# A change to a kernel

A Trainium2 kernel in raw Bass. Each change is traced through the code before it is run; then its result is given, and at the end why.

## The kernel

This version passes the check below.

~~~python
from contextlib import ExitStack
import concourse.bass as bass
from concourse import mybir
F32 = mybir.dt.float32
F16 = mybir.dt.float16
I32 = mybir.dt.int32
U16 = mybir.dt.uint16
U32 = mybir.dt.uint32
ALU = mybir.AluOpType
ACT = mybir.ActivationFunctionType
AX = mybir.AxisListType
MAX = bass.bass_isa.ReduceOp.max
P = 128
G = 4
R = 32
N = 512
LO_UP = 2.0 ** 11
H_EXP = 14
W_EXP = 12
INTER_EXP = -13
LEAST = 2.0 ** -100
EXP_BITS = 0x7F800000
GELU_C = 0.7978845608028654
GELU_A = 0.044715
CODE_MASK = 0x8E00
CODE_EXP = 14
def build(nc, x, itok, cond_w, gate_q, gate_s, up_q, up_s, down_q, down_s, out):
    B, C, H = x.shape
    SAMPLES, _, D = cond_w.shape
    MLP = gate_q.shape[0]
    TOK = B * D
    TG = TOK // N
    TT = TOK // P
    TPG = N // P
    KC = H // P
    SC = MLP // (2 * P)
    BG = 2 * G * KC
    BLK = 3 * BG
    PIECES = 6
    PB = BLK // PIECES
    PW = PB * R
    RING = TT // TPG
    HP = R // 2
    assert C == 64 and D == 64 and BG == 2 * H // R and TG == 4 and SC % 2 == 0
    ctx = ExitStack()
    with ctx:
        def sb(name, shape, dt):
            return ctx.enter_context(nc.sbuf_tensor(name, shape, dt))
        def sem(name):
            return ctx.enter_context(nc.semaphore(name))
        acc = sb("acc", [P, TT, H], F32)
        h_hi = sb("h_hi", [P, KC, TOK], F16)
        h_lo = sb("h_lo", [P, KC, TOK], F16)
        w_hi = sb("w_hi", [P, 2 * BLK, R], F16)
        w_lo = sb("w_lo", [P, 2 * BLK, R], F16)
        w_down_small = sb("w_down_small", [P, 2 * BG, R], F16)
        inter_hi = sb("inter_hi", [P, 2, 2, N], F16)
        inter_lo = sb("inter_lo", [P, 2, 2, N], F16)
        packed = sb("packed", [P, 2 * BLK, HP], I32)
        scales = sb("scales", [P, 2 * BLK], F32)
        shifted = sb("shifted", [P, 2, PB * HP], I32)
        codes = sb("codes", [P, 2, PB * HP], U16)
        w_row = sb("w_row", [P, PW], F32)
        w_col = sb("w_col", [P, PW], F32)
        scale_now = sb("scale_now", [P, PB], F32)
        poly = sb("poly", [P, 2, N], F32)
        tanh = sb("tanh", [P, 2, N], F32)
        inter = sb("inter", [P, 2, N], F32)
        x_col = sb("x_col", [P, RING, 2, H], F32)
        h_full = sb("h_full", [P, KC, TOK], F32)
        all_scales = sb("all_scales", [P, 3, MLP * (H // R) // P], F32)
        w_max = sb("w_max", [P, 3], F32)
        w_top = sb("w_top", [P, 3], F32)
        w_factor = sb("w_factor", [P, 3], F32)
        h_max = sb("h_max", [P, TT // 2], F32)
        h_most = sb("h_most", [P, 1], F32)
        h_top = sb("h_top", [P, 1], F32)
        h_factor = sb("h_factor", [P, 1], F32)
        gate_unit = sb("gate_unit", [P, 1], F32)
        down_unit = sb("down_unit", [P, 1], F32)
        h_square = sb("h_square", [P, 1], F32)
        w_product = sb("w_product", [P, 1], F32)
        mix = sb("mix", [P, TT, D], F32)
        who = sb("who", [P, B], I32)
        held = sb("held", [P, B], I32)
        chan = sb("chan", [P, TT], I32)
        row = sb("row", [P, TT], U32)
        bank = ctx.enter_context(nc.psum_tensor("bank", [P, 8, N], F32))
        gate_ps = [bank[:, 0, :], bank[:, 2, :]]
        up_ps = [bank[:, 1, :], bank[:, 3, :]]
        x_loaded = [sem(f"x_loaded{t}") for t in range(TG)]
        who_loaded = sem("who_loaded")
        chan_made = sem("chan_made")
        who_held = sem("who_held")
        row_made = sem("row_made")
        scales_loaded = sem("scales_loaded")
        w_max_done = sem("w_max_done")
        w_top_done = sem("w_top_done")
        w_power_done = sem("w_power_done")
        w_factor_done = sem("w_factor_done")
        h_full_done = sem("h_full_done")
        h_max_done = sem("h_max_done")
        h_most_done = sem("h_most_done")
        h_top_done = sem("h_top_done")
        h_power_done = sem("h_power_done")
        h_factor_done = sem("h_factor_done")
        unit_done = sem("unit_done")
        units_ready = sem("units_ready")
        w_small_done = sem("w_small_done")
        mix_loaded = [sem(f"mix_loaded{t}") for t in range(TG)]
        packed_loaded = [[sem(f"packed_loaded{p}{k}") for k in range(3)] for p in range(2)]
        x_turned = sem("x_turned")
        h_ready = sem("h_ready")
        h_hi_done = sem("h_hi_done")
        h_lo_done = sem("h_lo_done")
        shift_done = sem("shift_done")
        codes_done = sem("codes_done")
        scale_done = sem("scale_done")
        w_row_done = sem("w_row_done")
        w_col_done = sem("w_col_done")
        w_hi_done = sem("w_hi_done")
        w_lo_done = sem("w_lo_done")
        gate_ready = sem("gate_ready")
        up_ready = sem("up_ready")
        square_done = sem("square_done")
        poly_done = sem("poly_done")
        arg_done = sem("arg_done")
        tanh_done = sem("tanh_done")
        gelu_done = sem("gelu_done")
        inter_done = sem("inter_done")
        inter_hi_done = sem("inter_hi_done")
        inter_lo_done = sem("inter_lo_done")
        down_ready = sem("down_ready")
        acc_done = sem("acc_done")
        stored = sem("stored")
        x_tok = x.rearrange("(t b) c h -> t (b c) h", b=P // C)
        out_tok = out.rearrange("(t b) c h -> t (b c) h", b=P // C)
        LOADS = 2 * G
        def steps(eng, step):
            step(0, 0, 0, first=True)
            step(0, 0, 1, second=True)
            with eng.Fori(0, 2) as j:
                step(0, 1, j)
            with eng.Fori(1, SC // 2 - 1) as s:
                with eng.Fori(0, 2) as j:
                    step(s, 0, j)
                with eng.Fori(0, 2) as j:
                    step(s, 1, j)
            with eng.Fori(0, 2) as j:
                step(SC // 2 - 1, 0, j)
            with eng.Fori(0, 2) as j:
                step(SC // 2 - 1, 1, j, last=True)
        def number(s, par, j, q):
            return s * (2 * TG) + j * 2 + (par * TG + q)
        GATE, UP, DOWN = range(3)
        def stored_piece(t, slot, kind, half):
            if kind == DOWN:
                return t.rearrange("p (s n h o m) w -> p s n h o (m w)", s=2, n=3, h=2, o=1)[:, slot, kind, half]
            return t.rearrange("p (s n g c k) w -> p s n c g (k w)", s=2, n=3, c=2, k=KC)[:, slot, kind, half]
        def weight_piece(t, slot, kind, half):
            if kind == DOWN:
                return t.rearrange("p (s n h a k) r -> p s n h a k r", s=2, n=3, h=2, k=KC)[:, slot, kind, half]
            return t.rearrange("p (s n c k g) r -> p s n c g k r", s=2, n=3, c=2, k=KC)[:, slot, kind, half]
        def in_blocks(t):
            return t.rearrange("p (a k r) -> p a k r", k=KC, r=R)
        def piece(s, par, j, kind):
            return s * (2 * PIECES) + j * 3 + (par * PIECES + kind), par % 2, kind, j
        FIRST = [(0, 0, GATE, 0), (1, 0, UP, 0), (2, 0, GATE, 1), (3, 0, UP, 1),
                 (4, 0, DOWN, 0), (5, 0, DOWN, 1)]
        block = ctx.enter_context(nc.Block())
        @block.sync
        def _(sp):
            sp.dma_start(who[:, :], itok.rearrange("(o b) -> o b", o=1).to_broadcast([P, B])
                         ).then_inc(who_loaded, 16)
            def load(sc, par, kind):
                words, scale = ((gate_q, gate_s), (up_q, up_s), (down_q, down_s))[kind]
                rows = bass.ds(sc * (2 * P), 2 * P)
                blocks = slice(par * BLK + kind * BG, par * BLK + (kind + 1) * BG)
                run = 2 if kind == DOWN else KC
                for g in range(G):
                    to = slice(g * R, (g + 1) * R)
                    if kind == DOWN:
                        w_from = words[:, bass.ds(sc * (2 * G * HP) + g * 2 * HP, 2 * HP)]
                        s_from = scale[:, bass.ds(sc * (2 * G) + g * 2, 2)]
                    else:
                        w_from = words[rows, g * KC * HP:(g + 1) * KC * HP]
                        s_from = scale[rows, g * KC:(g + 1) * KC]
                    sp.dma_start(packed[to, blocks, :].rearrange("r (b k) w -> r b (k w)", k=run),
                                 w_from.rearrange("(b r) w -> r b w", r=R)).then_inc(packed_loaded[par][kind], 16)
                    sp.dma_start(scales[to, blocks].rearrange("r (b k) -> r b k", k=run),
                                 s_from.rearrange("(b r) k -> r b k", r=R)).then_inc(packed_loaded[par][kind], 16)
            def load_x(t):
                sp.dma_start(acc[:, t * TPG:(t + 1) * TPG, :],
                             x_tok[t * TPG:(t + 1) * TPG].rearrange("t p h -> p t h")
                             ).then_inc(x_loaded[t], 16)
            load_x(0)
            load(0, 0, GATE)
            load_x(1)
            load(0, 0, UP)
            load_x(2)
            load_x(3)
            load(0, 0, DOWN)
            for kind in (GATE, UP, DOWN):
                load(1, 1, kind)
            with sp.Fori(1, SC // 2) as s:
                for par in range(2):
                    sp.wait_ge(w_row_done, s * (2 * PIECES) - (1 - par) * PIECES)
                    for kind in (GATE, UP, DOWN):
                        load(s * 2 + par, par, kind)
            for t in range(TT):
                sp.wait_ge(acc_done, (SC - 1) * TT + t + 1)
                sp.dma_start(out_tok[t], acc[:, t, :]).then_inc(stored, 16)
            sp.wait_ge(stored, 16 * TT)
        @block.gpsimd
        def _(pool):
            for b in range(P // C):
                nc.gpsimd.iota(chan[b * C:(b + 1) * C, :], [[0, TT]], base=0,
                               channel_multiplier=1).then_inc(chan_made, 1)
            for kind, scale in enumerate((gate_s, up_s, down_s)):
                pool.dma_start(all_scales[:, kind, :],
                               scale.rearrange("(p n) k -> p (n k)", p=P)).then_inc(scales_loaded, 16)
            pool.wait_ge(row_made, 2)
            def gather(t):
                pool.indirect_dma_start(
                    out=mix[:, t, :], out_offset=None,
                    in_=cond_w.rearrange("s c d -> (s c) d"),
                    in_offset=bass.IndirectOffsetOnAxis(ap=row[:, t:t + 1], axis=0)
                ).then_inc(mix_loaded[t // TPG], 16)
            def weights_lo(n, slot, kind, half):
                pool.wait_ge(w_hi_done, n + 1)
                nc.gpsimd.tensor_tensor(weight_piece(w_lo, slot, kind, half), in_blocks(w_col[:, :]),
                                        weight_piece(w_hi, slot, kind, half),
                                        ALU.subtract).then_inc(w_lo_done, 1)
            for t in range(TPG):
                gather(t)
            pool.wait_ge(w_max_done, 1)
            pool.partition_all_reduce(w_top[:, :], w_max[:, :], P, MAX).then_inc(w_top_done, 1)
            for t in range(TPG, TT):
                gather(t)
            for p in FIRST[:4]:
                weights_lo(*p)
            pool.wait_ge(h_most_done, 1)
            pool.partition_all_reduce(h_top[:, :], h_most[:, :], P, MAX).then_inc(h_top_done, 1)
            for p in FIRST[4:]:
                weights_lo(*p)
            def step(s, par, j, first=False, second=False, last=False):
                if not last:
                    for kind in (GATE, UP, DOWN):
                        weights_lo(*piece(s, par + 1, j, kind))
            steps(pool, step)
        @block.scalar
        def _(act):
            def turn_x(pair):
                act.wait_ge(x_loaded[pair // 2], 16)
                if pair >= RING:
                    act.wait_ge(h_ready, pair - RING + 1)
                for i in range(2):
                    nc.scalar.activation(
                        x_col[:, pair % RING, i, :].rearrange("p (k g r) -> p g k r", k=KC, r=R),
                        acc[:, pair * 2 + i, :].rearrange("p (g k r) -> p g k r", k=KC, r=R),
                        ACT.Copy).then_inc(x_turned, 1)
            def keep_h(pair):
                act.wait_ge(h_ready, pair + 1)
                for b in range(P // C):
                    nc.scalar.activation(
                        h_full[:, :, pair * 2 * P:(pair + 1) * 2 * P].rearrange(
                            "p k (i b d) -> p b i k d", i=2, d=D)[:, b],
                        bank[:, (pair % 4) * 2 + b, :].rearrange("p (i k d) -> p i k d", i=2, d=D),
                        ACT.Copy).then_inc(h_full_done, 1)
            def weights_hi(n, slot, kind, half):
                act.wait_ge(w_col_done, n + 1)
                hi = weight_piece(w_hi, slot, kind, half)
                nc.scalar.activation(hi, in_blocks(w_col[:, :]), ACT.Copy).then_inc(w_hi_done, 1)
                if kind == DOWN:
                    act.wait_ge(w_hi_done, n + 1)
                    nc.scalar.activation(
                        w_down_small[:, :, :].rearrange("p (s h a k) r -> p s h a k r", s=2, h=2, k=KC)[:, slot, half],
                        hi, ACT.Copy, scale=1.0 / LO_UP).then_inc(w_small_done, 1)
            def hidden_hi(t):
                for kc in range(KC):
                    part = (slice(None), kc, slice(t * N, (t + 1) * N))
                    nc.scalar.activation(h_hi[part], h_full[part], ACT.Copy,
                                         scale=h_factor[:, :]).then_inc(h_hi_done, 1)
            turn_x(0)
            turn_x(1)
            keep_h(0)
            turn_x(2)
            keep_h(1)
            turn_x(3)
            weights_hi(*FIRST[0])
            keep_h(2)
            turn_x(4)
            keep_h(3)
            weights_hi(*FIRST[1])
            turn_x(5)
            keep_h(4)
            turn_x(6)
            keep_h(5)
            weights_hi(*FIRST[2])
            turn_x(7)
            keep_h(6)
            keep_h(7)
            weights_hi(*FIRST[3])
            act.wait_ge(h_factor_done, 1)
            act.wait_ge(h_full_done, TT)
            hidden_hi(0)
            weights_hi(*FIRST[4])
            weights_hi(*FIRST[5])
            act.wait_ge(units_ready, 1)
            def step(s, par, j, first=False, second=False, last=False):
                for q in range(2):
                    u = number(s, par, j, q)
                    for c in range(2):
                        act.wait_ge(gate_ready, u * 2 + (c + 1))
                        nc.scalar.activation(poly[:, c, :], gate_ps[c], ACT.Square,
                                             scale=gate_unit[:, :]).then_inc(square_done, 1)
                        if c == 1 and not last:
                            weights_hi(*piece(s, par + 1, j, DOWN if q else GATE))
                        act.wait_ge(arg_done, u * 2 + (c + 1))
                        nc.scalar.activation(tanh[:, c, :], tanh[:, c, :], ACT.Tanh).then_inc(tanh_done, 1)
                        act.wait_ge(inter_done, u * 2 + (c + 1))
                        if not first:
                            act.wait_ge(down_ready, u * TPG - TPG)
                        nc.scalar.activation(inter_hi[:, q, c, :], inter[:, c, :], ACT.Copy,
                                             scale=1.0 / LO_UP).then_inc(inter_hi_done, 1)
                        if first and (q, c) != (1, 1):
                            hidden_hi(q * 2 + c + 1)
                    if not last and q == 0:
                        weights_hi(*piece(s, par + 1, j, UP))
            steps(act, step)
        @block.vector
        def _(dve):
            dve.wait_ge(who_loaded, 16)
            nc.vector.tensor_scalar(held[:, :], who[:, :], 0.0, float(SAMPLES - 1), ALU.max,
                                    ALU.min).then_inc(who_held, 1)
            dve.wait_ge(who_held, 1)
            dve.wait_ge(chan_made, P // C)
            for b in range(P // C):
                half = slice(b * C, (b + 1) * C)
                nc.vector.scalar_tensor_tensor(row[half, :], held[half, :].rearrange("p (t b) -> p b t", b=P // C)[:, b],
                                               float(C), chan[half, :], ALU.mult, ALU.add).then_inc(row_made, 1)
            def unpack(n, slot, kind, half, loads):
                dve.wait_ge(packed_loaded[slot][kind], loads * (16 * LOADS))
                runs = 1 if kind == DOWN else G
                for t in range(2):
                    nc.vector.tensor_scalar(shifted[:, t, :].rearrange("p (a w) -> p a w", a=runs),
                                            stored_piece(packed, slot, kind, half), 28 - 4 * t, 3,
                                            ALU.logical_shift_left,
                                            ALU.arith_shift_right).then_inc(shift_done, 1)
            def mask(n, slot, kind, half):
                dve.wait_ge(shift_done, n * 2 + 2)
                nc.vector.tensor_scalar(codes[:, :, :],
                                        shifted[:, :, :].bitcast(U16).rearrange("p t (w e) -> p t w e", e=2)[:, :, :, 1],
                                        CODE_MASK, None, ALU.bitwise_and).then_inc(codes_done, 1)
                runs = 1 if kind == DOWN else G
                nc.vector.tensor_scalar(scale_now[:, :].rearrange("p (a k) -> p a k", a=runs),
                                        stored_piece(scales[:, :].unsqueeze(2), slot, kind, half),
                                        w_factor[:, kind:kind + 1], None, ALU.mult).then_inc(scale_done, 1)
            def scale(n, slot, kind, half):
                dve.wait_ge(codes_done, n + 1)
                dve.wait_ge(scale_done, n + 1)
                nc.vector.tensor_tensor(
                    w_row[:, :].rearrange("p (b i t) -> p t b i", t=2, i=HP),
                    codes[:, :, :].bitcast(F16).rearrange("p t (b i) -> p t b i", i=HP),
                    scale_now[:, :].unsqueeze(1).unsqueeze(3).to_broadcast([P, 2, PB, HP]),
                    ALU.mult).then_inc(w_row_done, 1)
            def turn(n, slot, kind, half):
                dve.wait_ge(w_row_done, n + 1)
                if not (isinstance(n, int) and n == 0):
                    dve.wait_ge(w_lo_done, n)
                nc.vector.transpose(w_col[:, :], w_row[:, :]).then_inc(w_col_done, 1)
            def first_piece(n, slot, kind, half):
                unpack(n, slot, kind, half, 1)
                mask(n, slot, kind, half)
                scale(n, slot, kind, half)
                turn(n, slot, kind, half)
            def largest_h(pair):
                dve.wait_ge(h_full_done, (pair + 1) * 2)
                nc.vector.tensor_reduce(h_max[:, pair:pair + 1], h_full[:, :, pair * 2 * P:(pair + 1) * 2 * P],
                                        AX.XY, ALU.max, apply_absolute_value=True).then_inc(h_max_done, 1)
            def power(top, done):
                nc.vector.tensor_scalar(top[:, :], top[:, :], LEAST, None, ALU.max).then_inc(done, 1)
                dve.wait_ge(done, 1)
                bits = top[:, :].bitcast(I32)
                nc.vector.tensor_scalar(bits, bits, EXP_BITS, None, ALU.bitwise_and).then_inc(done, 1)
                dve.wait_ge(done, 2)
            def inverse(out, top, exp, done):
                nc.vector.tensor_scalar(out[:, :].bitcast(I32), top[:, :].bitcast(I32), -1.0,
                                        float((254 + exp) << 23), ALU.mult, ALU.add).then_inc(done, 1)
            def hidden_lo(t):
                for kc in range(KC):
                    part = (slice(None), kc, slice(t * N, (t + 1) * N))
                    dve.wait_ge(h_hi_done, t * KC + kc + 1)
                    nc.vector.scalar_tensor_tensor(h_lo[part], h_full[part], h_factor[:, :], h_hi[part],
                                                   ALU.mult, ALU.subtract).then_inc(h_lo_done, 1)
            dve.wait_ge(scales_loaded, 16 * 3)
            nc.vector.tensor_reduce(w_max[:, :], all_scales[:, :, :], AX.X, ALU.max,
                                    apply_absolute_value=True).then_inc(w_max_done, 1)
            unpack(*FIRST[0], 1)
            dve.wait_ge(w_top_done, 1)
            power(w_top, w_power_done)
            inverse(w_factor, w_top, W_EXP + CODE_EXP, w_factor_done)
            dve.wait_ge(w_factor_done, 1)
            mask(*FIRST[0])
            scale(*FIRST[0])
            turn(*FIRST[0])
            largest_h(0)
            first_piece(*FIRST[1])
            largest_h(1)
            largest_h(2)
            first_piece(*FIRST[2])
            largest_h(3)
            largest_h(4)
            first_piece(*FIRST[3])
            largest_h(5)
            largest_h(6)
            largest_h(7)
            dve.wait_ge(h_max_done, TT // 2)
            nc.vector.tensor_reduce(h_most[:, :], h_max[:, :], AX.X, ALU.max).then_inc(h_most_done, 1)
            nc.vector.tensor_scalar(w_product[:, :], w_top[:, 0:1], w_top[:, 1:2], w_top[:, 2:3],
                                    ALU.mult, ALU.mult).then_inc(unit_done, 1)
            dve.wait_ge(h_top_done, 1)
            power(h_top, h_power_done)
            inverse(h_factor, h_top, H_EXP, h_factor_done)
            nc.vector.tensor_scalar(gate_unit[:, :], h_top[:, :], w_top[:, 0:1], 2.0 ** -(H_EXP + W_EXP),
                                    ALU.mult, ALU.mult).then_inc(unit_done, 1)
            nc.vector.tensor_scalar(h_square[:, :], h_top[:, :], h_top[:, :], 2.0 ** -(INTER_EXP + W_EXP),
                                    ALU.mult, ALU.mult).then_inc(unit_done, 1)
            dve.wait_ge(unit_done, 3)
            nc.vector.tensor_tensor(down_unit[:, :], h_square[:, :], w_product[:, :], ALU.mult).then_inc(units_ready, 1)
            dve.wait_ge(h_factor_done, 1)
            dve.wait_ge(units_ready, 1)
            hidden_lo(0)
            first_piece(*FIRST[4])
            first_piece(*FIRST[5])
            def gelu(n, c):
                dve.wait_ge(square_done, n)
                nc.vector.tensor_scalar(poly[:, c, :], poly[:, c, :], GELU_C * GELU_A, GELU_C,
                                        ALU.mult, ALU.add).then_inc(poly_done, 1)
                dve.wait_ge(poly_done, n)
                nc.vector.scalar_tensor_tensor(tanh[:, c, :], gate_ps[c], gate_unit[:, :], poly[:, c, :],
                                               ALU.mult, ALU.mult).then_inc(arg_done, 1)
                dve.wait_ge(tanh_done, n)
                nc.vector.scalar_tensor_tensor(tanh[:, c, :], tanh[:, c, :], 1.0, gate_ps[c],
                                               ALU.add, ALU.mult).then_inc(gelu_done, 1)
                dve.wait_ge(gelu_done, n)
                dve.wait_ge(up_ready, n)
                nc.vector.scalar_tensor_tensor(
                    inter[:, c, :], tanh[:, c, :], 0.5 * LO_UP * 2.0 ** (INTER_EXP - 2 * (H_EXP + W_EXP)),
                    up_ps[c], ALU.mult, ALU.mult).then_inc(inter_done, 1)
            def split_lo(n, q, c):
                dve.wait_ge(inter_hi_done, n)
                nc.vector.scalar_tensor_tensor(inter_lo[:, q, c, :], inter_hi[:, q, c, :], -LO_UP, inter[:, c, :],
                                               ALU.mult, ALU.add).then_inc(inter_lo_done, 1)
            def add_down(done, group, half):
                for i in (2 * half, 2 * half + 1):
                    dve.wait_ge(down_ready, done + (i + 1))
                    tile = acc[:, bass.ds(group * TPG + i, 1), :].rearrange("p o h -> p (o h)")
                    nc.vector.scalar_tensor_tensor(tile, bank[:, 4 + i, :], down_unit[:, :], tile,
                                                   ALU.mult, ALU.add).then_inc(acc_done, 1)
            def step(s, par, j, first=False, second=False, last=False):
                for q in range(2):
                    u = number(s, par, j, q)
                    group = j * 2 if q else j * -2 + 3
                    follows = not (first and q == 0)
                    p, p_up = piece(s, par + 1, j, DOWN if q else GATE), piece(s, par + 1, j, UP)
                    loads = s + ((par + 1) // 2 + 1)
                    if not last:
                        unpack(*p, loads)
                    gelu(u * 2 + 1, 0)
                    if not last:
                        mask(*p)
                    split_lo(u * 2 + 1, q, 0)
                    if first:
                        hidden_lo(q * 2 + 1)
                    if follows:
                        add_down(u * TPG - TPG, group, 0)
                    if not last:
                        scale(*p)
                        turn(*p)
                        if q == 0:
                            unpack(*p_up, loads)
                    gelu(u * 2 + 2, 1)
                    if not last and q == 0:
                        mask(*p_up)
                    split_lo(u * 2 + 2, q, 1)
                    if first and q == 0:
                        hidden_lo(2)
                    if not last and q == 0:
                        scale(*p_up)
                        turn(*p_up)
                    if follows:
                        add_down(u * TPG - TPG, group, 1)
            steps(dve, step)
            add_down((SC * TG - 1) * TPG, TG - 1, 0)
            add_down((SC * TG - 1) * TPG, TG - 1, 1)
        @block.tensor
        def _(pe):
            for pair in range(TT // 2):
                if pair % 2 == 0:
                    pe.wait_ge(mix_loaded[pair // 2], 16 * TPG)
                if pair >= 4:
                    pe.wait_ge(h_full_done, (pair - 3) * 2)
                for i in range(2):
                    pe.wait_ge(x_turned, pair * 2 + i + 1)
                    for kc in range(KC):
                        for b in range(P // C):
                            rows = slice(b * C, (b + 1) * C)
                            last = nc.tensor.matmul(
                                bank[:, (pair % 4) * 2 + b, (i * KC + kc) * D:(i * KC + kc + 1) * D],
                                x_col[rows, pair % RING, i, kc * P:(kc + 1) * P],
                                mix[rows, pair * 2 + i, :], start=True, stop=True)
                last.then_inc(h_ready, 1)
            pe.wait_ge(h_full_done, TT)
            def thrice(ps, terms):
                for n, (a_hi, a_lo, b_hi, b_lo, b_hi_for_lo) in enumerate(terms):
                    nc.tensor.matmul(ps, a_hi, b_hi, start=(n == 0), stop=False)
                    nc.tensor.matmul(ps, a_hi, b_lo, start=False, stop=False)
                    last = nc.tensor.matmul(ps, a_lo, b_hi_for_lo, start=False, stop=(n == len(terms) - 1))
                return last
            def gate_up(par, group, c):
                tokens = bass.ds(group * N, N)
                for n, (ps, ready) in enumerate(((gate_ps[c], gate_ready), (up_ps[c], up_ready))):
                    w = [v[:, :, :].rearrange("p (s n c k g) r -> p s n c k (g r)", s=2, n=3, c=2,
                                              k=KC)[:, par, n, c] for v in (w_hi, w_lo)]
                    thrice(ps, [(w[0][:, kc], w[1][:, kc], h_hi[:, kc, tokens], h_lo[:, kc, tokens],
                                 h_hi[:, kc, tokens]) for kc in range(KC)]).then_inc(ready, 1)
            def down(slot, q, half, freed):
                w = [v[:, :, :].rearrange("p (s n b c) r -> p s n c b r", s=2, n=3, c=2)[:, slot, DOWN]
                     for v in (w_hi, w_lo)]
                small = w_down_small[:, :, :].rearrange("p (s b c) r -> p s c b r", s=2, c=2)[:, slot]
                for i in (2 * half, 2 * half + 1):
                    if freed is not None:
                        pe.wait_ge(acc_done, freed + (i + 1))
                    tile = slice(i * P, (i + 1) * P)
                    thrice(bank[:, 4 + i, :],
                           [(inter_hi[:, q, c, tile], inter_lo[:, q, c, tile], w[0][:, c], w[1][:, c], small[:, c])
                            for c in range(2)]).then_inc(down_ready, 1)
            def step(s, par, j, first=False, second=False, last=False):
                for q in range(2):
                    u = number(s, par, j, q)
                    slot = par if q else (j if par else j * -1 + 1)
                    freed = None if first else u * TPG - 2 * TPG
                    follows = not (first and q == 0)
                    if first or second:
                        pe.wait_ge(h_lo_done, (j * 2 + q + 1) * KC)
                    pe.wait_ge(w_lo_done, s * (2 * PIECES) + (par * PIECES + 2))
                    if follows:
                        pe.wait_ge(inter_done, u * 2 - 1)
                    gate_up(par, j * 2 + q, 0)
                    if follows:
                        pe.wait_ge(inter_lo_done, u * 2)
                        if q:
                            pe.wait_ge(w_lo_done, s * (2 * PIECES) + (par + 1) * PIECES)
                            pe.wait_ge(w_small_done, s * 4 + (par + 1) * 2)
                        down(slot, 1 - q, 0, freed)
                        pe.wait_ge(inter_done, u * 2)
                    pe.wait_ge(w_lo_done, s * (2 * PIECES) + (par * PIECES + (4 if first else 5)))
                    gate_up(par, j * 2 + q, 1)
                    if follows:
                        down(slot, 1 - q, 1, freed)
            steps(pe, step)
            pe.wait_ge(inter_lo_done, SC * TG * 2)
            down(1, 1, 0, (SC * TG - 2) * TPG)
            down(1, 1, 1, (SC * TG - 2) * TPG)
_INS = ['x', 'itok_B_1_198', 'L0_cond_weights', 'L0_ffn_gate_W_packed', 'L0_ffn_gate_scales',
        'L0_ffn_up_W_packed', 'L0_ffn_up_scales', 'L0_ffn_down_W_packed', 'L0_ffn_down_scales']
def kernel(**inputs):
    import numpy as np
    import concourse.bacc as bacc
    from concourse.bass_utils import run_bass_kernel_spmd as run
    nc = bacc.Bacc("TRN2", target_bir_lowering=False, num_devices=1)
    arrays, args = {}, []
    for name in _INS:
        a = np.ascontiguousarray(inputs[name])
        arrays[name] = a
        args.append(nc.dram_tensor(name, a.shape, mybir.dt.from_np(a.dtype), kind="ExternalInput").ap())
    out = nc.dram_tensor("out", arrays['x'].shape, F32, kind="ExternalOutput").ap()
    build(nc, *args, out)
    return run(nc, [arrays], core_ids=[0]).results[0]["out"]
~~~

## The check

Each version is built for the chip and then run in the instruction-level simulator with its race detector on. The run must end, and the outputs must be finite and agree with the reference within bounds. A version can fail by a data race, a semaphore race, a deadlock, NaN or inf, wrong values, a read of memory that it has not written, or a refusal by the build. The simulator fills memory that was never written with NaN and refuses most reads of bytes that still belong to an earlier tile.

## Change 1, to the kernel above

~~~diff
--- before.py
+++ after.py
@@ -81,6 +81,7 @@
         h_square = sb("h_square", [P, 1], F32)
         w_product = sb("w_product", [P, 1], F32)
         mix = sb("mix", [P, TT, D], F32)
+        mix_pair = sb("mix_pair", [P, TT, P // C, D], F32)
         who = sb("who", [P, B], I32)
         held = sb("held", [P, B], I32)
         chan = sb("chan", [P, TT], I32)
@@ -107,6 +108,8 @@
         unit_done = sem("unit_done")
         units_ready = sem("units_ready")
         w_small_done = sem("w_small_done")
+        mix_cleared = sem("mix_cleared")
+        mix_placed = sem("mix_placed")
         mix_loaded = [sem(f"mix_loaded{t}") for t in range(TG)]
         packed_loaded = [[sem(f"packed_loaded{p}{k}") for k in range(3)] for p in range(2)]
         x_turned = sem("x_turned")
@@ -216,6 +219,7 @@
             for b in range(P // C):
                 nc.gpsimd.iota(chan[b * C:(b + 1) * C, :], [[0, TT]], base=0,
                                channel_multiplier=1).then_inc(chan_made, 1)
+            nc.gpsimd.memset(mix_pair[:, :, :, :], 0.0).then_inc(mix_cleared, 1)
             for kind, scale in enumerate((gate_s, up_s, down_s)):
                 pool.dma_start(all_scales[:, kind, :],
                                scale.rearrange("(p n) k -> p (n k)", p=P)).then_inc(scales_loaded, 16)
@@ -261,12 +265,10 @@
                         ACT.Copy).then_inc(x_turned, 1)
             def keep_h(pair):
                 act.wait_ge(h_ready, pair + 1)
-                for b in range(P // C):
-                    nc.scalar.activation(
-                        h_full[:, :, pair * 2 * P:(pair + 1) * 2 * P].rearrange(
-                            "p k (i b d) -> p b i k d", i=2, d=D)[:, b],
-                        bank[:, (pair % 4) * 2 + b, :].rearrange("p (i k d) -> p i k d", i=2, d=D),
-                        ACT.Copy).then_inc(h_full_done, 1)
+                nc.scalar.activation(
+                    h_full[:, :, pair * 2 * P:(pair + 1) * 2 * P].rearrange("p k (i t) -> p i k t", i=2),
+                    bank[:, pair % 4 * 2:pair % 4 * 2 + 2, :].rearrange("p i (k t) -> p i k t", k=KC),
+                    ACT.Copy).then_inc(h_full_done, 1)
             def weights_hi(n, slot, kind, half):
                 act.wait_ge(w_col_done, n + 1)
                 hi = weight_piece(w_hi, slot, kind, half)
@@ -302,7 +304,7 @@
             keep_h(7)
             weights_hi(*FIRST[3])
             act.wait_ge(h_factor_done, 1)
-            act.wait_ge(h_full_done, TT)
+            act.wait_ge(h_full_done, TT // 2)
             hidden_hi(0)
             weights_hi(*FIRST[4])
             weights_hi(*FIRST[5])
@@ -375,7 +377,7 @@
                 scale(n, slot, kind, half)
                 turn(n, slot, kind, half)
             def largest_h(pair):
-                dve.wait_ge(h_full_done, (pair + 1) * 2)
+                dve.wait_ge(h_full_done, pair + 1)
                 nc.vector.tensor_reduce(h_max[:, pair:pair + 1], h_full[:, :, pair * 2 * P:(pair + 1) * 2 * P],
                                         AX.XY, ALU.max, apply_absolute_value=True).then_inc(h_max_done, 1)
             def power(top, done):
@@ -393,6 +395,12 @@
                     dve.wait_ge(h_hi_done, t * KC + kc + 1)
                     nc.vector.scalar_tensor_tensor(h_lo[part], h_full[part], h_factor[:, :], h_hi[part],
                                                    ALU.mult, ALU.subtract).then_inc(h_lo_done, 1)
+            def place_mix(t):
+                dve.wait_ge(mix_loaded[t], 16 * TPG)
+                for b in range(P // C):
+                    part = (slice(b * C, (b + 1) * C), slice(t * TPG, (t + 1) * TPG))
+                    nc.vector.tensor_copy(mix_pair[part + (b,)], mix[part]).then_inc(mix_placed, 1)
+            dve.wait_ge(mix_cleared, 1)
             dve.wait_ge(scales_loaded, 16 * 3)
             nc.vector.tensor_reduce(w_max[:, :], all_scales[:, :, :], AX.X, ALU.max,
                                     apply_absolute_value=True).then_inc(w_max_done, 1)
@@ -404,17 +412,18 @@
             mask(*FIRST[0])
             scale(*FIRST[0])
             turn(*FIRST[0])
+            place_mix(0)
+            first_piece(*FIRST[1])
+            place_mix(1)
             largest_h(0)
-            first_piece(*FIRST[1])
+            first_piece(*FIRST[2])
+            place_mix(2)
             largest_h(1)
             largest_h(2)
-            first_piece(*FIRST[2])
-            largest_h(3)
-            largest_h(4)
+            place_mix(3)
             first_piece(*FIRST[3])
-            largest_h(5)
-            largest_h(6)
-            largest_h(7)
+            for pair in range(3, TT // 2):
+                largest_h(pair)
             dve.wait_ge(h_max_done, TT // 2)
             nc.vector.tensor_reduce(h_most[:, :], h_max[:, :], AX.X, ALU.max).then_inc(h_most_done, 1)
             nc.vector.tensor_scalar(w_product[:, :], w_top[:, 0:1], w_top[:, 1:2], w_top[:, 2:3],
@@ -498,20 +507,19 @@
         def _(pe):
             for pair in range(TT // 2):
                 if pair % 2 == 0:
-                    pe.wait_ge(mix_loaded[pair // 2], 16 * TPG)
+                    pe.wait_ge(mix_placed, (pair // 2 + 1) * (P // C))
                 if pair >= 4:
-                    pe.wait_ge(h_full_done, (pair - 3) * 2)
+                    pe.wait_ge(h_full_done, pair - 3)
                 for i in range(2):
                     pe.wait_ge(x_turned, pair * 2 + i + 1)
                     for kc in range(KC):
-                        for b in range(P // C):
-                            rows = slice(b * C, (b + 1) * C)
-                            last = nc.tensor.matmul(
-                                bank[:, (pair % 4) * 2 + b, (i * KC + kc) * D:(i * KC + kc + 1) * D],
-                                x_col[rows, pair % RING, i, kc * P:(kc + 1) * P],
-                                mix[rows, pair * 2 + i, :], start=True, stop=True)
+                        last = nc.tensor.matmul(
+                            bank[:, pair % 4 * 2 + i, kc * P:(kc + 1) * P],
+                            x_col[:, pair % RING, i, kc * P:(kc + 1) * P],
+                            mix_pair[:, pair * 2 + i, :, :].rearrange("p b d -> p (b d)"),
+                            start=True, stop=True)
                 last.then_inc(h_ready, 1)
-            pe.wait_ge(h_full_done, TT)
+            pe.wait_ge(h_full_done, TT // 2)
             def thrice(ps, terms):
                 for n, (a_hi, a_lo, b_hi, b_lo, b_hi_for_lo) in enumerate(terms):
                     nc.tensor.matmul(ps, a_hi, b_hi, start=(n == 0), stop=False)
~~~

### Trace

1. The hunks in order.
- New SBUF tensor `mix_pair` [P, TT, 2, D] fp32.
- New semaphores `mix_cleared` and `mix_placed`.
- GpSimd: a memset of `mix_pair` to 0, incrementing `mix_cleared`.
- `keep_h`: one activation per pair over two banks, so `h_full_done` gains 1 per pair instead of 2.
- ScalarE: the wait on `h_full_done` becomes `TT // 2`.
- `largest_h`: the wait becomes `pair + 1`.
- VectorE: new `place_mix(t)` copies `mix` into the diagonal blocks of `mix_pair`, after a wait on `mix_cleared`.
- VectorE prologue reordered, with four `place_mix` calls interleaved.
- TensorE: waits on `mix_placed`; one 128-row matmul per (i, kc) into bank `pair % 4 * 2 + i`; `h_full_done` waits halved.

2. Shapes. `TG == 4` gives TOK = 2048, TT = 16, TPG = 4, RING = 4, B = 32. `BG == 2 * H // R` reads 8·KC = H/16, true for any H. The old output columns run to 2·KC·64 ≤ 512, so KC ≤ 4, and `add_down` pairs `bank[:, 4 + i, :]` (512 columns) with a row of H. Hence H = 512, KC = 4, BG = 32, BLK = 96, PB = 16, PW = 512.

3. Does `mix_pair` (16·2·64·4 = 8192 bytes) still fit in SBUF? Bytes per partition: acc 32768, h_hi and h_lo 32768, w_hi and w_lo 24576, w_down_small 4096, inter_hi and inter_lo 8192, packed 12288, scales 768, shifted 2048, codes 1024, w_row and w_col 4096, scale_now 64, poly, tanh and inter 12288, x_col 16384, h_full 32768, mix 4096, who and held 256, chan and row 128, small scalars about 100. The sum is about 188,700, or 196,900 with `mix_pair`. `all_scales` adds 3·(MLP·16/128)·4 = 1.5·MLP bytes. MLP is not printed. The Trainium skill, "SBUF — State Buffer", gives about 208 KiB usable, 212,992 bytes, which leaves 16,000 bytes: enough up to MLP near 10,000. With H = 512 an MLP of 2048 would cost 3072 bytes. The total cannot be closed exactly, but the margin is wide.

4. Is the product the same? Old: for each b, out[h, d] = sum over rows of half b of x_col[c, h]·mix[c, d], stored at token i·128 + b·64 + d. New: rhs is `mix_pair[:, tile]` as `p (b d)`, 128 columns. Column b·64 + d holds mix[p, d] on partitions of half b and 0 elsewhere, since `place_mix` writes `mix_pair[b*64:(b+1)*64, 4t:4t+4, b]`. The contraction over 128 partitions adds exact zeros from the other half, times finite x. The output for (i, kc) lands in bank `pair % 4 * 2 + i`, columns kc·128 + b·64 + d. `keep_h` reads `p i (k t)` with k = 4, t = 128 and writes `h_full[p, k, pair*256 + i*128 + t]`. With t = b·64 + d this is the old token index.

5. PSUM flags. Each matmul has `start=True, stop=True` and writes 128 columns inside one bank. A start clears bits, not data, so kc = 1 leaves the columns of kc = 0 readable. Nothing accumulates in this phase, and the later `thrice` groups open with `start=(n == 0)`.

6. Operand legality. The activation reads PSUM with dims p, i (step 512), k, t: 1024 elements over two banks. The Trainium skill, "Advanced Engine Details and Errata", states that trn2 lets one instruction read several banks. The slice stays inside the row of the tensor `bank`. The copies in `place_mix` are fp32 to fp32, start at partition 0 or 64 on both sides, and have one input. `part + (b,)` indexes three dims and leaves D, shape [64, 4, 64] on both sides. The memset targets SBUF, legal for GpSimd. The matmul operands are both fp32 with 128 partitions.

7. Who writes `mix_pair` before the matmul reads it? The memset covers all bytes. `dve.wait_ge(mix_cleared, 1)` precedes every `place_mix`, so the copies follow the zeroing. `place_mix(t)` waits on `mix_loaded[t]` for 64, four gathers on a semaphore of their own, the full count. TensorE waits for `mix_placed` at 2, 4, 6, 8 for pairs 0, 2, 4, 6. Only VectorE increments it, twice per call, in t order; pair 2 reads tiles 4 and 5, written by `place_mix(1)`, count 4. Pair 7 reads tiles 14 and 15, covered by the wait for 8 at pair 6. The zero blocks reach TensorE through the chain memset, `mix_cleared`, copy, `mix_placed`. The removed TensorE wait on `mix_loaded` is not missed, since TensorE no longer reads `mix`. The memset's neighbours, the iotas and scale DMAs, touch other tensors.

8. `h_full_done` counts. Eight `keep_h` calls give a final 8. Pair 4 reuses banks 0 and 1 and waits for 1, which is `keep_h(0)`; pair 7 reuses banks 6 and 7 and waits for 4, `keep_h(3)`. While `keep_h(p)` reads its banks, TensorE can be at most on pair p + 3, on other banks. `largest_h(7)` waits for 8. Both final waits are `TT // 2` = 8. All four users were changed.

9. Can the new order form a cycle? TensorE now depends on VectorE's progress.
- VectorE reaches `turn(FIRST[0])` needing only `w_top_done`, which GpSimd gives after gathers 0 to 3. Then `place_mix(0)` frees pairs 0 and 1.
- ScalarE: `keep_h(0)`, `turn_x(2)`, `keep_h(1)`, `turn_x(3)`, then `weights_hi(FIRST[0])` with `w_col_done` 1 already met. It stops at `keep_h(2)`, needing `mix_placed` 4.
- GpSimd issues gathers 4 to 15 before any `weights_lo`, then gives `w_lo_done` 1. `turn(1)` passes, `place_mix(1)` runs, pairs 2 and 3 run.
- ScalarE: `keep_h(2)`, `turn_x(4)` (h_ready 1), `keep_h(3)`, `weights_hi(FIRST[1])`, so `w_lo_done` reaches 2. `largest_h(0)` and `turn(2)` pass, `place_mix(2)` frees pairs 4 and 5.
- `largest_h(1)` and `largest_h(2)` need 2 and 3, met. `place_mix(3)` follows.
- ScalarE: `keep_h(4)`, `turn_x(6)`, `keep_h(5)`, `weights_hi(FIRST[2])`, so `w_lo_done` reaches 3 and `turn(3)` passes.
- After `turn_x(7)` (h_ready 4), `keep_h(6)` and `keep_h(7)` need `mix_placed` 8, given before `first_piece(FIRST[3])`. `largest_h(3..7)` complete.
Every wait has a producer earlier in this order.

10. Coverage of `h_max`: calls 0, 1, 2 and `range(3, 8)` write all eight columns, and `h_max_done` reaches 8. The relative order of the `first_piece` calls is unchanged, so reuse of `shifted`, `codes`, `w_row` and `w_col` keeps its guards.

11. Weighing. No fault was found in counts, layout or order. The riskiest new access is the matmul read of `mix_pair`, including zero blocks written by GpSimd; it is closed by `dve.wait_ge(mix_cleared, 1)` together with `pe.wait_ge(mix_placed, (pair // 2 + 1) * (P // C))`. Residual risks are the unprinted MLP in the space total and the two-bank activation. The version is expected to pass.

Verdict before the run: it passes the check (chance of passing: 90 in 100).

### Result

The version failed with a data race.

~~~text
RaceCondition: Serialization hazard (Pool instruction with Q7 core 0 writing SBUF partitions 64-79 then Pool instruction with Q7 core 4 writing SBUF partitions 64-79): the earlier instruction is Pool instruction #7 and engine Pool is only synchronized with Pool instructions through #4 when the current instruction issues; two Q7 cores both reading, or both writing, the same 16 SBUF partitions at the same time can corrupt data and hang the Pool engine (seen on trn2 hardware). Make the Pool engine wait for the earlier instruction's completion before it issues the current one.
Earlier instruction:
I-338 :  PL Iota out=[dt.int32@chan_set+1024:[[16, 64], [1, 16]]] pattern=[[0, 16]] base=0 channel_multiplier=1  update:S[chan_made]++1
Current instruction:
I-339 :  PL Memset out=[dt.float32@mix_pair_set:[[2048, 128], [1, 2048]]] mode=Const constant=0  update:S[mix_cleared]++1
~~~

## Trying a fix

The message names two adjacent Pool instructions: I-338, the `iota` for `b` = 1, is the earlier one (Pool #7), and I-339, the new `memset`, issues with Pool synchronized only through #4. A Pool compute instruction counts its Q7 cores from its start partition. The `iota` starts at partition 64, so core 0 writes 64-79; the `memset` starts at 0, so core 4 writes 64-79. Core 4 has no share in that `iota` and may start the `memset` while core 0 still writes. Different tensors do not help, since the partitions are the same. The added line `nc.gpsimd.memset(mix_pair[:, :, :, :], 0.0)` set this off. Pool has to wait for both `chan_made` increments first. Putting the `memset` before the `iota` loop would only reverse the pair.

~~~diff
--- before.py
+++ after.py
@@ -220,4 +220,5 @@
                 nc.gpsimd.iota(chan[b * C:(b + 1) * C, :], [[0, TT]], base=0,
                                channel_multiplier=1).then_inc(chan_made, 1)
+            pool.wait_ge(chan_made, P // C)
             nc.gpsimd.memset(mix_pair[:, :, :, :], 0.0).then_inc(mix_cleared, 1)
             for kind, scale in enumerate((gate_s, up_s, down_s)):
~~~

`chan_made` reaches 2 from the two `iota` instructions ahead of the wait, so the wait ends and both are complete before the `memset` issues. The next full-width Pool computation, on `w_top`, waits for `w_max_done`, which VectorE gives only after `mix_cleared`. No count or space changes. What remains is a fault that the first one hid, such as the gathers beside the `memset`, the two-bank read in `keep_h`, or the space total; none is evident. Chance of passing: 88 in 100.

The patched version passed the check.

The run confirms that `pool.wait_ge(chan_made, P // C)` cures the fault, since both `iota` instructions complete before the `memset` issues, and the check finds no second fault behind it. The patched version was not run on a chip. The wait gives up the overlap of `iota` and `memset`, and the three `all_scales` loads now stand behind it in Pool's order. Wait and `memset` could stand together after those loads; that order was not tried.

## Why change 1 failed

The deciding rule is in the message: two Q7 cores may not both write, or both read, the same 16 partitions at once, a hazard seen on trn2. The Trainium skill, "GPSIMD Engine Reference", adds that consecutive Pool instructions are no barrier between cores. Before the change the two iotas covered disjoint partitions, and every later Pool compute instruction stood behind `pool.wait_ge(row_made, 2)`, which VectorE meets only after `chan_made`.

The trace in hindsight. Step 7 went wrong in its last sentence: "The memset's neighbours, the iotas and scale DMAs, touch other tensors." The sentence is true as it stands, but it was used as if two GpSimd instructions conflict only through shared bytes. It asked neither which partitions each covers nor which core serves them. Step 6 closed the same instruction on legality alone: "The memset targets SBUF, legal for GpSimd." Step 11 then found no fault in order, and its residual risks, MLP and the two-bank activation, leave the memset out.

The printed code shows where to look: the change made the memset the only GpSimd compute instruction after the iotas that is not behind `row_made`. With that order missing, a chance of 90 was too high.

Step 9's "needing only `w_top_done`" is loose: `mix_cleared`, `scales_loaded` and `packed_loaded` are needed too. The sums in step 3 (about 188,700 and 196,900) and the counts in steps 7 and 8 recount correctly, and the run of the patched version bears out the rest of the change. The trace named no fault at all.

To carry over. When a GpSimd compute instruction is added, work out for it and for its GpSimd neighbours, before and after, which core serves which 16 partitions, counting from each operand's start partition. Where two different cores would both read, or both write, the same partitions, look for a wait between the two instructions that orders the later one after the earlier one's completion, either directly or through another engine. Different tensors do not remove the hazard.
